# A change to a kernel

A Trainium2 kernel in raw Bass. Each change is traced through the code before it is run; then its result is given, and at the end why.

## The inputs

The reference program's inputs, by name, type and shape:

~~~text
x: float32 [64, 32, 512]
condB_codebook: float32 [64]
itok_Bx16_0_63: int32 [64, 16]
itok_B_207_1644: int32 [64]
L0_cond_weight: float32 [512, 512]
L0_cond_scale_log: float32 [512, 4, 1]
L0_cond_lora_A: float32 [64, 512]
L0_cond_lora_B: float32 [512, 64]
L1_cond_Wq: float32 [4096, 512]
L1_cond_Wk: float32 [1024, 512]
L1_cond_Wv: float32 [1024, 512]
L1_cond_Wo: float32 [512, 4096]
L1_cond_q_norm_w: float32 [128]
L1_cond_k_norm_w: float32 [128]
L1_cond_k_cache: float32 [64, 32, 8, 128]
L1_cond_v_cache: float32 [64, 32, 8, 128]
~~~

## The kernel

This version passes the check below. Parts that the changes do not touch are left out, as marked.

~~~python
import concourse.bass as bass
from concourse import mybir
from concourse.alu_op_type import AluOpType as ALU
from contextlib import ExitStack
ACT = mybir.ActivationFunctionType
AX = mybir.AxisListType
F32 = mybir.dt.float32
F16 = mybir.dt.float16
BF16 = mybir.dt.bfloat16
I32 = mybir.dt.int32
U32 = mybir.dt.uint32
P = 128
B, S, HID = 64, 32, 512
D, HQ, HK = 128, 32, 8
REP = HQ // HK
PAGES, PSIZE, NPP = 64, 32, 16
L = NPP * PSIZE
NKEY = L + S
TILES = B * S // P
BPT = P // S
HALVES = 2
KVH = HK // HALVES
QHH = KVH * REP
IC = HID // P
CH = L // P
UPT = BPT * KVH
GROUPS = KVH + 2
# ... lines 28 to 30 left out
NORMED = [0, 1, 3, 4, 5]
QUERY_GROUPS = len(NORMED) - 1
PPC = P // PSIZE
# ... lines 34 to 37 left out
OWN = QHH
PIECES = (GROUPS + KVH) * 4
PIECE_SLOTS = list(range(1, OWN + 1)) + [UPT * t + sl for t in range(1, TILES) for sl in (1, 8, 13)][:PIECES]
NUM_CHUNK = 8
PASSES = [(c, a, b) for c in range(IC) for a, b in ((0, 0), (0, 1), (1, 0))]
NPASS = len(PASSES)
FIRST_PLAN = dict(
    proj={2 * k + 2 + i: (k, i) for k in range(GROUPS) for i in range(2)},
    squares={2 * k + 3: k for k in NORMED}, scale={2 * k + 4: k for k in NORMED},
    rope={2 * k + 4: k for k in NORMED}, add={2 * k + 5: k for k in NORMED},
    turn={2 * k + 5: k for k in NORMED}, turned={2 * k + 6: k for k in NORMED}, values=7)
TILE_PLAN = dict(
    proj={0: [(0, 0, 8)], 1: [(0, 8, 12), (1, 0, 4)], 2: [(1, 4, 12)], 3: [(2, 0, 8)], 4: [(2, 8, 12)],
          5: [(3, 0, 6)], 6: [(3, 6, 12)], 7: [(4, 0, 6)], 8: [(4, 6, 12)], 9: [(5, 0, 6)], 10: [(5, 6, 12)]},
# ... lines 52 to 58 stand in the diff
SCALE = 1.0 / D ** 0.5
NEG = -1e30
# ... lines 61 to 65 left out
def build(nc, x, codebook, block_table, seqlens, weight, scale_log, lora_A, lora_B,
# ... lines 67 to 77 left out
    wd_d = nc.dram_tensor("weights_split", (GROUPS + KVH, P, 4, 2 * HID), F16).ap()
# ... lines 79 to 82 left out
    with ctx:
# ... lines 84 to 100 left out
        kTn = sb("kTn", [P, 2, 2, KVH * P], F16)
# ... lines 102 to 110 left out
        wsrc = sb("wsrc", [P, 2, HID], F32)
        wdst = sb("wdst", [P, 2, HID], F16)
# ... lines 113 to 115 left out
        split = sb("split", [P, 2, HID], F16)
# ... lines 117 to 119 left out
        rows = sb("rows", [P, HALVES * NB4], U32)
        page_no = sb("page_no", [1, 2 * NUM_CHUNK * NPP], I32)
        ident = sb("ident", [P, P], F32)
# ... lines 123 to 132 left out
        WOp = pb("WOp", [P, 512], F32)
        TRp = pb("TRp", [P, 512], F32)
# ... lines 135 to 145 stand in the diff
            "proj_done", "sq_done", "var_done", "rstd_done", "scaled", "rope_part", "rope_done",
            "tr_done", "tr_hi", "tr_lo", "split_high", "split_low", "keys_turned", "vn_hi", "vn_lo", "y_done", "yin_loaded", "y_stored", "xT_loaded")}
        G = type("G", (), block_sems)
# ... lines 149 to 151 left out
        wsrc_loaded = [G.wsrc_loaded_0, G.wsrc_loaded_1]
# ... lines 153 to 207 left out
        negident = p5[:, 0, :]
# ... lines 209 to 213 left out
        vin = [pf[:, 2048:3072], pf[:, 3072:4096], v5[:, 0, :, :].rearrange("p b n -> p (b n)").bitcast(F32)]
        kst = [pages[:, c0:c0 + 1024].rearrange("p (q h l n) -> p q h l n", q=PPC, h=KVH, l=2) for c0 in (8192, 9216, 14336, 15360)]
        vst = [pages[:, 10240 + 2048 * r:10240 + 2048 * (r + 1)].rearrange("p (f l n) -> p f l n", f=HALVES, l=2) for r in range(2)]
# ... lines 217 to 241 left out
        NC = PAGES // PPC
        NI = NC * HALVES
        with nc.Block() as block:
            def bank_ready(phase, k):
                return (G.pair_sums, 3 * phase + k + 1) if k < 3 else (G.summed, NP * (phase + 1))
            @block.sync
            def _(sp):
# ... lines 249 to 255 stand in the diff
                sp.dma_start(cbc[:, 0:1], codebook[0:NCB - 1].rearrange("(n o) -> n o", o=1)).then_inc(G.codebook_loaded, 16)
                sp.dma_start(cbc[:, 1:2], codebook[1:NCB].rearrange("(n o) -> n o", o=1)).then_inc(G.codebook_loaded, 16)
                sp.dma_start(lB, lora_B.rearrange("(c p) r -> p c r", p=P)).then_inc(G.lora_loaded, 16)
                sp.dma_start(lA, lora_A).then_inc(G.lora_loaded, 16)
                sp.dma_start(slog.rearrange("p (c g) -> p c g", c=4), scale_log.rearrange("(c p) g o -> p c (g o)", p=P)).then_inc(G.loaded, 16)
                sp.dma_start(wgt.rearrange("p (c i) -> p c i", c=4), weight.rearrange("(c p) i -> p c i", p=P)).then_inc(G.weight_loaded, 16)
# ... lines 262 to 268 left out
                sp.dma_start(bt_raw, page_list.to_broadcast([P, B * NPP])).then_inc(G.pages_loaded, 16)
                load(1)
                sp.wait_ge(G.norm_done_first, 1)
                load(2)
                for c in range(NC):
                    for f in range(HALVES):
                        n = HALVES * c + f
# ... lines 276 to 282 stand in the diff
                        load(c + 3)
                sp.wait_ge(G.pages_bounded, 2)
# ... lines 285 to 290 left out
                for done in vst_stored:
                    sp.wait_ge(done, 16 * NC // 2)
# ... lines 293 to 301 left out
            def _(pe):
                def turn(n):
# ... lines 304 to 307 left out
                    for h in range(KVH):
                        m = nc.tensor.matmul(t_bank[n % 3][:, h * P:(h + 1) * P], kin[c % 3][:, (f * KVH + h) * D:(f * KVH + h + 1) * D], ident[:, :],
                                             start=(h == 0), stop=(h == KVH - 1), is_transpose=True)
                    m.then_inc(G.kt_turned, 1)
                def rest(n):
# ... lines 313 to 324 stand in the diff
                    m = nc.tensor.transpose(TRp[0:64, c * P:(c + 1) * P], lB[:, c, :], ident[:, :])
                m.then_inc(G.lora_turned, 1)
                pe.wait_ge(G.lora_copied, 1)
                for c in range(4):
                    if c >= 2:
                        pe.wait_ge(G.delta_done, c - 1)
                    nc.tensor.matmul(PR[:, c % 2, :], lBT[:, c * P:(c + 1) * P], lA, start=True, stop=True).then_inc(G.deltas, 1)
                pe.wait_ge(G.sq_done, 1)
                nc.tensor.matmul(TRp[:, 0:NCB], tiny[0:63, 8:9].to_broadcast([63, P]), ident[0:63, 0:NCB], start=True, stop=True).then_inc(G.jump_turned, 1)
                turn(0)
                turn(1)
                turn(2)
# ... lines 337 to 344 stand in the diff
                    pe.wait_ge(G.diag_done, 2 * (j + 1) if phase == 0 else 2 * NP)
                    for k in range(4):
                        if phase == 1 and j == 0:
                            pe.wait_ge(G.sums_out, k + 1)
                        m = nc.tensor.matmul(q_bank[k], pair_weights[j], mask16[step % RING][:, k * 512:(k + 1) * 512], start=(j == 0), stop=(j == NP - 1))
                        if j == NP - 1 and k < 3:
                            m.then_inc(G.pair_sums, 1)
                    m.then_inc(G.summed, 1)
# ... lines 353 to 361 stand in the diff
                    pe.wait_ge(G.sums_out, 4 + k + 1)
                    nc.tensor.matmul(q_bank[k], joined[0], sums[0][k], start=True, stop=False)
                    nc.tensor.matmul(q_bank[k], joined[1], sums[1][k], start=False, stop=True).then_inc(G.bank_joined, 1)
                for k in range(4):
                    pe.wait_ge(G.weff_done, k + 1)
# ... lines 367 to 374 left out
            def _(a):
                def keys_high(n):
# ... lines 377 to 379 left out
                    nc.scalar.activation(kst[n % 4][:, :, :, 0, :], t_bank[n % 3].rearrange("p (h q n) -> p q h n", h=KVH, q=PPC), ACT.Copy).then_inc(G.kt_hi, 1)
                def keys_low(n):
                    a.wait_ge(G.kt_rest, n + 1)
                    nc.scalar.activation(kst[n % 4][:, :, :, 1, :], t_bank[n % 3].rearrange("p (h q n) -> p q h n", h=KVH, q=PPC), ACT.Copy).then_inc(G.kt_lo, 1)
                def values_high(c):
                    a.wait_ge(vin_loaded[c % 3], 16 * (c // 3 + 1))
# ... lines 386 to 394 stand in the diff
                def sums_out(phase, k):
                    a.wait_ge(*bank_ready(phase, k))
                    nc.scalar.activation(sums[phase][k], q_bank[k], ACT.Copy).then_inc(G.sums_out, 1)
                a.wait_ge(G.lora_turned, 1)
                nc.scalar.activation(lBT, TRp[0:64, :], ACT.Copy).then_inc(G.lora_copied, 1)
                for c in range(4):
                    a.wait_ge(G.deltas, c + 1)
                    nc.scalar.activation(delta[:, c * HID:(c + 1) * HID], PR[:, c % 2, :], ACT.Copy, scale=LORA_SCALE).then_inc(G.delta_done, 1)
# ... lines 403 to 406 left out
                a.wait_ge(G.norm_done_first, 1)
                for phase in range(2):
                    rows_of = norm[64 * phase:64 * phase + 64, :]
                    for half in range(2):
# ... lines 411 to 418 stand in the diff
                    phase, j = divmod(step, NP)
                    if phase == 0 and j + AHEAD < NP:
                        weights_of_pair(j + AHEAD)
                    if phase == 1 and j == 0:
                        for k in range(4):
                            sums_out(0, k)
                    if step == 36:
# ... lines 426 to 428 left out
                        nc.scalar.activation(cs[:, :, 0, :], ak.rearrange("p (t f) -> p t f", t=TILES), ACT.Sin, bias=halfpi, scale=-1.0).then_inc(G.trig_done, 1)
                    if step in (47, 50, 56, 59):
                        place = (47, 50, 56, 59).index(step)
                        w, h8 = place // 2, place % 2
# ... lines 433 to 435 left out
                    if step % 2 == 0 and step // 2 + 2 < NI:
# ... lines 437 to 448 stand in the diff
                for k in range(4):
                    a.wait_ge(G.weff_turned, k + 1)
                    nc.scalar.activation(weT[:, :, 0, k * P:(k + 1) * P], t_bank[(NI + k) % 3].rearrange("p (c n) -> p c n", c=IC), ACT.Copy, scale=WS).then_inc(G.weff_hi, 1)
            @block.vector
            def _(v):
# ... lines 454 to 538 left out
                v.wait_ge(G.loaded, 16)
# ... lines 540 to 555 left out
                v.wait_ge(G.weight_loaded, 16)
                for c in range(4):
                    cols = slice(c * HID, (c + 1) * HID)
                    v.wait_ge(G.delta_done, c + 1)
                    V.tensor_tensor(norm[:, cols], wgt[:, cols], delta[:, cols], ALU.add).then_inc(G.norm_sum, 1)
                for c in range(4):
                    cols = slice(c * HID, (c + 1) * HID)
                    v.wait_ge(G.norm_sum, c + 1)
                    m = V.tensor_tensor(norm[:, cols].rearrange("p (g i) -> p g i", i=P), norm[:, cols].rearrange("p (g i) -> p g i", i=P),
                                        rscale_t[:, 4 * c:4 * c + 4].rearrange("p (g o) -> p g o", o=1).to_broadcast([P, 4, P]), ALU.mult)
                m.then_inc(G.norm_done_first, 1)
                v.wait_ge(G.jump_turned, 1)
                V.tensor_copy(jump2[0:64, :], TRp[0:64, 0:NCB:2])
# ... lines 569 to 574 stand in the diff
                    phase, j = divmod(step, NP)
                    if step >= RING:
                        v.wait_ge(G.summed, step - RING + 1)
                    if j == 0:
                        v.wait_ge(rows_paired[phase], 2 * 16)
# ... lines 580 to 585 stand in the diff
                        v.wait_ge(G.mask_table, 16)
                        V.tensor_copy(seq_colf, seq_col).then_inc(G.mask_table, 1)
# ... lines 588 to 590 left out
                def weff_low(k):
                    v.wait_ge(G.weff_hi, k + 1)
                    V.scalar_tensor_tensor(weT[:, :, 1, k * P:(k + 1) * P], t_bank[(NI + k) % 3].rearrange("p (c n) -> p c n", c=IC), WS,
                                           weT[:, :, 0, k * P:(k + 1) * P], ALU.mult, ALU.subtract).then_inc(G.weff_lo, 1)
                for k in range(4):
                    c0, c1 = k * 512, (k + 1) * 512
                    a_ = acc[:, c0:c1]
                    v.wait_ge(G.bank_joined, k + 1)
                    V.scalar_tensor_tensor(a_, q_bank[k], base, norm[:, c0:c1], ALU.add, ALU.subtract).then_inc(G.weff_chain, 1)
                    v.wait_ge(G.weff_chain, 3 * k + 1)
                    V.tensor_tensor(a_, a_, norm[:, c0:c1], ALU.add).then_inc(G.weff_chain, 1)
                    v.wait_ge(G.weff_chain, 3 * k + 2)
                    V.tensor_tensor(a_.rearrange("p (g i) -> p g i", i=P), a_.rearrange("p (g i) -> p g i", i=P),
                                    scale_t[:, 4 * k:4 * k + 4].rearrange("p (g o) -> p g o", o=1).to_broadcast([P, 4, P]), ALU.mult).then_inc(G.weff_chain, 1)
                    v.wait_ge(G.weff_chain, 3 * k + 3)
                    V.tensor_tensor(a_, a_, delta[:, c0:c1], ALU.add).then_inc(G.weff_done, 1)
# ... lines 607 to 671 left out
        def load_numbers(sp, chunk):
            first = 2 + chunk * NUM_CHUNK
            n = min(NUM_CHUNK, HALVES * B - first)
            place = chunk % 2 * NUM_CHUNK
            sp.dma_start(page_no[0:1, place * NPP:(place + n) * NPP], page_row[:, first * NPP:(first + n) * NPP]).then_inc(G.numbers_loaded, 16)
        def load_pages(sp, numbers, buf, which=range(NPP)):
# ... lines 678 to 686 left out
        def load_new_values(sp, tile):
            for place, part in enumerate((0, 1, 0)):
                sp.dma_start(v5[place * S:(place + 1) * S, tile % 2, :, :], vn_d[tile % 2, part].rearrange("(b p) n -> p b n", b=BPT)).then_inc(v5_loaded[tile % 2], 16)
        def load_xT(sp, tile):
            sp.dma_start(xT[:, :, :, :].rearrange("p c l n -> p (c l n)"), xT_d[tile % TILES]).then_inc(G.xT_loaded, 16)
        def load_table(sp, tile):
            sp.dma_start(rope_s[:, :], rope_d[tile % TILES]).then_inc(G.table_loaded, 16)
# ... lines 694 to 703 stand in the diff
            sp.dma_start(Wt[:, :].rearrange("p (c n) -> p c n", c=IC * 2)[:, :, GROUP_COL[k]:GROUP_COL[k] + HID], wd_d[k].rearrange("p c (l n) -> p (c l) n", l=2)).then_inc(wt_loaded[k], 16)
        def load_output_group(sp, g):
            sp.dma_start(WoT[:, 4 * g:4 * g + 4, :, :].rearrange("p c l n -> p (c l n)"), wd_d[GROUPS + g].rearrange("p c n -> p (c n)")).then_inc(wot_loaded[g], 16)
# ... lines 707 to 709 left out
        def first_block():
# ... lines 711 to 728 left out
            with nc.Block() as block:
# ... lines 730 to 859 left out
                def _(a):
# ... lines 861 to 884 left out
                    def scale_heads(k):
                        m_ = norm_no(k)
                        a.wait_ge(G.rstd_done, 2 * (m_ + 1))
                        for j in range(4):
                            m = nc.scalar.activation(qn[:, m_ % 2, j * D:(j + 1) * D], bank(k)[:, j * D:(j + 1) * D], ACT.Copy,
                                                     scale=rstd[m_ % 2][:, j:j + 1])
# ... lines 891 to 978 left out
                def _(g):
                    def root(k):
                        m_ = norm_no(k)
                        g.wait_ge(G.var_done, m_ + 1)
                        nc.gpsimd.tensor_scalar(rstd[m_ % 2], var[m_ % 2], 1.0 / D, EPS * WS * WS, ALU.mult, ALU.add).then_inc(G.rstd_done, 1)
# ... lines 984 to 1003 left out
        def tile_block(tts, proj, wo):
            NT = len(tts)
            NU = UPT * NT
            NB = BPT * NT
            FLUSH = 4
            plan = TILE_PLAN
# ... lines 1010 to 1019 stand in the diff
            def bank(k):
# ... lines 1021 to 1025 left out
            with nc.Block() as block:
                def rotated(tt, k, part):
                    nt = 1 - tt
# ... lines 1029 to 1032 left out
                def _(sp):
# ... lines 1034 to 1040 left out
                    load_numbers(sp, 1)
                    load_table(sp, 1)
# ... lines 1043 to 1049 stand in the diff
                        if batch < NB:
                            chunk, place = divmod(batch - 2, NUM_CHUNK)
                            if place == 0 and chunk >= 1:
                                sp.wait_ge(G.numbers_loaded, 16 * chunk)
                                if 2 + (chunk + 1) * NUM_CHUNK < NB:
                                    load_numbers(sp, chunk + 1)
                            numbers = page_numbers(chunk % 2 * NUM_CHUNK + place)
# ... lines 1057 to 1067 stand in the diff
                                load_piece(sp, own)
                                own += 1
# ... lines 1070 to 1072 left out
                            sp.wait_ge(G.qk_done, KVH * (past + 1))
                        if batch < NB:
                            for part in (range(0, 5), range(5, 10), range(10, NPP)):
                                load_pages(sp, numbers, batch % KBUFS, part)
                                if own < OWN + 2 and (past >= 0 or own < 4):
                                    sp.wait_ge(G.w_turned, own - 1)
                                    load_piece(sp, own)
# ... lines 1080 to 1088 stand in the diff
                            if ti >= 1:
                                sp.wait_ge(G.pv_done, UPT * ti)
# ... lines 1091 to 1098 left out
                        if ti == TILES - 2:
                            for k in ((0, 1), (2, 3), (4, 5), ())[b]:
                                sp.wait_ge(G.w_stored, 16 * 4 * (k + 1))
                                sp.wait_ge(G.proj_done, GROUPS * ti + k + 1)
                                load_group(sp, k)
                        if ti == TILES:
                            for g, parts in (((), (), ((0, 4),), ((1, 6), (2, 7), (3, 9)))[b]):
                                sp.wait_ge(G.w_stored, 16 * PIECES)
                                sp.wait_ge(G.wo_part, NWO * wo.index(ti) + parts)
                                load_output_group(sp, g)
                    for buf in range(KBUFS):
                        sp.wait_ge(k_loaded[buf], 16 * NPP * sum(n % KBUFS == buf for n in range(2, NB)))
# ... lines 1111 to 1115 left out
                def _(pe):
                    c5_out = Op[:, P:2 * P]
                    def scores(u):
                        tt, b, h, par = unit(u)
# ... lines 1120 to 1144 left out
                    def values(u):
                        tt, b, h, par = unit(u)
# ... lines 1147 to 1162 left out
                        nc.tensor.matmul(o, v5[:, tt, b, h * D:(h + 1) * D], p5[:, u % 2, :], start=False, stop=True).then_inc(G.pv_done, 1)
                    def project(ti, tt, k, m0, m1):
# ... lines 1165 to 1176 left out
                        for i in range(m0, m1):
                            c, xl, wl = PASSES[i]
                            m = nc.tensor.matmul(bank(k), xT[:, c, xl, :], Wp[:, c, wl, GROUP_COL[k]:GROUP_COL[k] + HID], start=(i == 0), stop=(i == NPASS - 1))
                        if m1 == NPASS:
                            m.then_inc(G.proj_done, 1)
                    def turn_rotated(ti, k, sl):
                        m_ = norm_no(ti, k)
# ... lines 1184 to 1204 stand in the diff
                        if first == 0 and n >= 1:
                            pe.wait_ge(G.y_done, n)
                        if ready or first == 0:
                            pe.wait_ge(G.o_lo, ready or UPT * ti)
                        if first == 0 and ti == 1:
                            pe.wait_ge(G.w_lo, OWN)
# ... lines 1211 to 1216 left out
                        m.then_inc(G.wo_part, 1)
                    for s, tt, sl in slots:
# ... lines 1219 to 1222 left out
                        if ti in proj:
                            for k, m0, m1 in plan["proj"].get(sl, ()):
                                project(ti, tt, k, m0, m1)
                        late = sl in plan["proj"]
                        if ti in wo and sl in plan["wo"] and not late:
                            output(ti, tt, *plan["wo"][sl])
# ... lines 1229 to 1231 left out
                            turn_new(s - 2)
                        if ti in wo and sl in plan["wo"] and late:
# ... lines 1234 to 1240 stand in the diff
                            turn_probs(s - 2)
                        if s > NU:
                            group = s - NU - 1
                            output(NT, tts[0], 4 * group, 4 * group + 4, NU - KVH + 1 + group)
# ... lines 1245 to 1247 left out
                    for group in (2, 3):
                        output(NT, tts[0], 4 * group, 4 * group + 4, NU - KVH + 1 + group)
                @block.scalar
                def _(a):
                    c5_out = Op[:, P:2 * P]
                    def new_probs(u):
# ... lines 1254 to 1256 left out
                        nc.scalar.activation(p5[:, u % 2, :], c5_out, ACT.Copy).then_inc(G.p5_done, 1)
                    def probs_high(u):
# ... lines 1259 to 1261 left out
                        nc.scalar.activation(pts[:, u % 2, 0, :], PTp[:, :], ACT.Copy).then_inc(G.pt_hi, 1)
                    def exps(u):
# ... lines 1264 to 1266 left out
                        nc.scalar.activation(masked[:, u % 3, :], masked[:, u % 3, :], ACT.Exp, bias=nmax[u % 2], scale=-1.0, accum_out=psum_row[u % 2]).then_inc(G.exp_done, 1)
                    def o_high(u):
                        tt, b, h, par = unit(u)
# ... lines 1270 to 1287 left out
                    def scale_heads(ti, k):
# ... lines 1289 to 1292 left out
                        for j in range(4):
                            m = nc.scalar.activation(qn[:, m_ % 2, j * D:(j + 1) * D], bank(k)[:, j * D:(j + 1) * D], ACT.Copy,
                                                     scale=rstd[m_ % 2][:, j:j + 1])
                        m.then_inc(G.scaled, 1)
                    def new_values(ti, tt):
# ... lines 1298 to 1300 left out
                        nc.scalar.activation(vn[:, 0, :], bank(2), ACT.Copy, scale=1.0 / WS).then_inc(G.vn_hi, 1)
                    def rotated_high(ti, tt, k):
                        if k == 0:
                            a.wait_ge(G.rope_done, norm_no(ti, k) + 1)
                            if ti >= 1:
                                a.wait_ge(G.keys_turned, 16 * ti)
                            nc.scalar.activation(split[:, 0, :], qr[:, norm_no(ti, k) % 2, :], ACT.Copy).then_inc(G.split_high, 1)
                            return
                        a.wait_ge(G.tr_done, turn_no(ti, k) + 1)
# ... lines 1310 to 1319 stand in the diff
                            o_high(s - 4)
                        if s >= 3:
                            new_probs(s - 3)
                        if ti in proj and sl in plan["turned"]:
                            rotated_high(ti, tt, plan["turned"][sl])
                        if s - 1 in piece_at:
                            piece_high(piece_at[s - 1])
# ... lines 1327 to 1329 left out
                        if ti in proj:
                            if sl in plan["scale"]:
                                scale_heads(ti, plan["scale"][sl])
                            if sl in plan["squares"]:
# ... lines 1334 to 1342 stand in the diff
                            new_probs(s - 3)
                        if s - 2 < NU:
                            probs_high(s - 2)
                @block.vector
                def _(v):
                    V = nc.vector
                    def maxima(u):
                        tt, b, h, par = unit(u)
# ... lines 1351 to 1361 left out
                    def probs_low(u):
                        v.wait_ge(G.pt_hi, u + 1)
                        V.tensor_tensor(pts[:, u % 2, 1, :], PTp[:, :], pts[:, u % 2, 0, :], ALU.subtract).then_inc(G.pt_lo, 1)
# ... lines 1365 to 1369 left out
                    def o_low(u):
                        tt, b, h, par = unit(u)
# ... lines 1372 to 1377 left out
                    def rotate(ti, tt, k):
# ... lines 1379 to 1383 left out
                        if m_ >= 2 and kb == 0:
                            v.wait_ge(G.split_low, before + 1)
# ... lines 1386 to 1398 left out
                    def rotated_low(ti, tt, k):
                        if k == 0:
                            v.wait_ge(G.split_high, ti + 1)
                            V.tensor_tensor(split[:, 1, :], qr[:, norm_no(ti, k) % 2, :], split[:, 0, :], ALU.subtract).then_inc(G.split_low, 1)
# ... lines 1403 to 1406 left out
                        V.tensor_tensor(dst, src, high, ALU.subtract).then_inc(G.tr_lo, 1)
                    def new_values_low(ti, tt):
                        v.wait_ge(G.vn_hi, ti + 1)
                        V.scalar_tensor_tensor(vn[:, 1, :], bank(2), 1.0 / WS, vn[:, 0, :], ALU.mult, ALU.subtract).then_inc(G.vn_lo, 1)
                    def residual(ti):
                        n = wo.index(ti)
                        v.wait_ge(G.wo_part, NWO * (n + 1) if ti < NT else NWO * n + QHH // 4)
                        v.wait_ge(G.yin_loaded, 16 * (n + 1))
# ... lines 1415 to 1421 stand in the diff
                            normalise(s - 1)
                        if s >= 4:
                            o_low(s - 4)
                        maxima(s)
                        if ti in proj:
                            if sl in plan["turned"]:
                                rotated_low(ti, tt, plan["turned"][sl])
                            if sl == plan["values_low"]:
# ... lines 1430 to 1448 left out
                def _(g):
                    def root(ti, k):
                        m_ = norm_no(ti, k)
                        g.wait_ge(G.var_done, m_ + 1)
                        nc.gpsimd.tensor_scalar(rstd[m_ % 2], var[m_ % 2], 1.0 / D, EPS * WS * WS, ALU.mult, ALU.add).then_inc(G.rstd_done, 1)
# ... lines 1454 to 1459 left out
                    def new_columns(u):
# ... lines 1461 to 1467 left out
                        nc.gpsimd.tensor_tensor(n5[:, u % 2, 2 * S:3 * S], new, n5[:, u % 2, 0:S], ALU.subtract).then_inc(G.n5_done, 1)
                    for s, tt, sl in slots:
                        ti = s // UPT
                        if ti in proj and sl in plan["root"]:
                            root(ti, plan["root"][sl])
                        if s >= 1:
                            new_columns(s - 1)
                        if ti in proj and sl in plan["add"]:
                            add_rotated(ti, plan["add"][sl])
                        m, place = divmod(s - 3, KVH)
# ... lines 1478 to 1484 stand in the diff
                        g.wait_ge(v_loaded[par], 16 * CH * sum(n % 2 == par for n in range(2, NB)))
# ... lines 1486 to 1488 left out
        tile_block([t % 2 for t in range(ALL_TILES)], proj=range(ALL_TILES - 1), wo=range(1, ALL_TILES + 1))
# ... lines 1490 to 1509 left out
~~~

## The check

Each version is built for the chip and then run in the instruction-level simulator with its race detector on. The run must end, and the outputs must be finite and agree with the reference within bounds. A version can fail by a data race, a semaphore race, a deadlock, NaN or inf, wrong values, a read of memory that it has not written, or a refusal by the build. The simulator fills memory that was never written with NaN and refuses most reads of bytes that still belong to an earlier tile.

## Change 1, to the kernel above

~~~diff
--- before.py
+++ after.py
@@ -52,7 +52,7 @@
     squares={1: 0, 3: 1, 6: 3, 8: 4, 10: 5}, values=5, values_low=6,
     root={2: 0, 4: 1, 7: 3, 9: 4, 11: 5}, scale={2: 0, 4: 1, 7: 3, 9: 4, 11: 5},
     rope={3: 0, 5: 1, 8: 3, 10: 4, 12: 5}, add={4: 0, 6: 1, 9: 3, 11: 4, 13: 5},
-    keys=14, turn={6: 1, 10: 3, 12: 4, 14: 5}, turned={6: 0, 7: 1, 11: 3, 13: 4, 15: 5},
+    turn={6: 1, 10: 3, 12: 4, 14: 5}, turned={6: 0, 7: 1, 11: 3, 13: 4, 15: 5},
     wo={4: (0, 1), 7: (1, 2), 8: (2, 3), 9: (3, 4), 11: (4, 7), 12: (7, 9), 13: (9, 12), 14: (12, 14), 15: (14, 16)})
 WS = 64.0
 EPS = 1e-6
@@ -135,11 +135,11 @@
         PR = pb("PR", [P, 2, 512], F32)
         block_sems = {n: sem(n) for n in (
             "loaded", "codebook_loaded", "tables_loaded", "positions", "angles", "abs_done", "trig_done", "table_part", "table_done", "bank_summed", "weff_turned", "weff_hi", "weff_lo", "const_done", "chain_v", "chain_g", "chain_a", "pe_done", "evac_hi", "evac_lo", "jump_turned", "x_first", "stage_first", "stage_loaded_0", "stage_loaded_1",
-            "table_loaded", "wsrc_loaded_0", "wsrc_loaded_1", "w_turned", "w_hi", "w_lo", "w_stored", "wo_part",
+            "table_loaded", "wsrc_loaded_0", "wsrc_loaded_1", "w_turned", "w_hi", "w_lo", "w_stored", "w_moved", "wo_part",
             "wt_loaded_0", "wt_loaded_1", "wt_loaded_2", "wt_loaded_3", "wt_loaded_4", "wt_loaded_5", "wot_loaded_0", "wot_loaded_1", "wot_loaded_2", "wot_loaded_3", "x_loaded_0", "x_loaded_1", "x_loaded_2", "x_loaded_3", "xa_done", "xa_hi", "xa_lo", "mm_done", "x1_done", "xb_done", "xb_hi", "xb_lo", "x1_stored_0", "x1_stored_1", "xT_stored_0", "xT_stored_1", "table_stored",
             "k_loaded_0", "k_loaded_1", "k_loaded_2", "v_loaded_0", "v_loaded_1", "numbers_loaded",
             "mask_loaded_0", "mask_loaded_1", "mask_table", "mask_stored", "mask16_done", "diag_done", "summed", "kin_0", "kin_1", "kin_2", "vin_0", "vin_1", "vin_2", "kt_turned", "kt_hi", "kt_lo", "v_hi", "v_lo",
-            "kst_0", "kst_1", "kst_2", "kst_3", "kt_rest", "v_rest", "lora_loaded", "weight_loaded", "pages_loaded", "lora_turned", "lora_copied", "deltas", "delta_done", "norm_sum", "norm_done_first", "steps_ready", "rows_paired_0", "rows_paired_1", "pair_sums", "sums_out", "bank_joined", "vst_0", "vst_1", "weff_done", "weff_chain",
+            "kst_0", "kst_1", "kst_2", "kst_3", "kt_rest", "v_rest", "v_lo_second", "lora_loaded", "weight_loaded", "pages_loaded", "lora_turned", "lora_copied", "deltas", "delta_done", "norm_sum", "norm_done_first", "steps_ready", "rows_paired_0", "rows_paired_1", "pair_sums", "sums_out", "bank_joined", "vst_0", "vst_1", "weff_done", "weff_chain",
             "qk_done", "max_done", "exp_done", "rinv_done", "norm_done",
             "n5_high", "n5_done", "c5_done", "p5_done", "v5_loaded_0", "v5_loaded_1", "pages_bounded", "pages_stored", "vn_stored", "v5_zero",
             "pt_done", "pt_hi", "pt_lo", "pv_done", "o_hi", "o_lo",
@@ -249,7 +249,8 @@
                 def load(c):
                     if c >= 3:
                         sp.wait_ge(G.kt_turned, 2 * (c - 2))
-                        sp.wait_ge(G.v_lo, 2 * (c - 2))
+                        sp.wait_ge(G.v_lo, c - 2)
+                        sp.wait_ge(G.v_lo_second, c - 2)
                     sp.dma_start(kin[c % 3], k_chunks[c]).then_inc(kin_loaded[c % 3], 16)
                     sp.dma_start(vin[c % 3], v_chunks[c]).then_inc(vin_loaded[c % 3], 16)
                 sp.dma_start(cb_raw, codebook.rearrange("(o n) -> o n", o=1).to_broadcast([P, NCB])).then_inc(G.codebook_loaded, 16)
@@ -276,7 +277,8 @@
                         sp.wait_ge(G.kt_lo, n + 1)
                         sp.dma_start(kT_d[f * PAGES + PPC * c:f * PAGES + PPC * (c + 1), :, :].rearrange("q d x -> d q x"),
                                      kst[n % 4].rearrange("p q h l n -> p q (h l n)")).then_inc(kst_stored[n % 4], 16)
-                    sp.wait_ge(G.v_lo, 2 * (c + 1))
+                    sp.wait_ge(G.v_lo, c + 1)
+                    sp.wait_ge(G.v_lo_second, c + 1)
                     sp.dma_start(v_d[c * P * HALVES:(c + 1) * P * HALVES, :].rearrange("(p f) x -> p f x", f=HALVES),
                                  vst[c % 2].rearrange("p f l n -> p f (l n)")).then_inc(vst_stored[c % 2], 16)
                     if c + 3 < NC:
@@ -313,12 +315,12 @@
                     pe.wait_ge(G.kt_hi, n + 1)
                     nc.tensor.matmul(t_bank[n % 3].rearrange("p (h q n) -> p h q n", h=KVH, q=PPC), negident,
                                      kst[n % 4][:, :, :, 0, :].rearrange("p q h n -> p h q n"), start=False, stop=True, skip_group_check=True).then_inc(G.kt_rest, 1)
-                def values_rest(c, f):
+                def values_rest(c):
                     pe.wait_ge(G.v_hi, c + 1)
-                    if c + f >= 1:
-                        pe.wait_ge(G.v_lo, 2 * c + f)
-                    nc.tensor.matmul(TRp[:, :], ident[:, :], vin[c % 3][:, f * HID:(f + 1) * HID], start=True, stop=False)
-                    nc.tensor.matmul(TRp[:, :], negident, vst[c % 2][:, f, 0, :], start=False, stop=True).then_inc(G.v_rest, 1)
+                    if c >= 1:
+                        pe.wait_ge(G.v_lo, c)
+                    nc.tensor.matmul(TRp[:, :], ident[:, :], vin[c % 3][:, 0:HID], start=True, stop=False)
+                    nc.tensor.matmul(TRp[:, :], negident, vst[c % 2][:, 0, 0, :], start=False, stop=True).then_inc(G.v_rest, 1)
                 pe.wait_ge(G.lora_loaded, 2 * 16)
                 pe.wait_ge(G.const_done, 2)
                 for c in range(4):
@@ -337,8 +339,7 @@
                 pe.wait_ge(G.const_done, 3)
                 rest(0)
                 pe.wait_ge(G.steps_ready, 1)
-                values_rest(0, 0)
-                values_rest(0, 1)
+                values_rest(0)
                 for step in range(STEPS):
                     phase, j = divmod(step, NP)
                     pe.wait_ge(G.mask16_done, step + 1)
@@ -353,9 +354,7 @@
                     if step % 2 == 0 and step // 2 + 1 < NI:
                         rest(step // 2 + 1)
                     if step % 4 == 2 and step // 4 + 1 < NC:
-                        values_rest(step // 4 + 1, 0)
-                    if step % 4 == 0 and 1 <= step // 4 < NC:
-                        values_rest(step // 4, 1)
+                        values_rest(step // 4 + 1)
                     if step % 2 == 1 and step // 2 + 3 < NI:
                         turn(step // 2 + 3)
                 for k in range(4):
@@ -386,9 +385,9 @@
                     if c >= 2:
                         a.wait_ge(vst_stored[c % 2], 16 * (c // 2))
                     nc.scalar.activation(vst[c % 2][:, :, 0, :], vin[c % 3].rearrange("p (f n) -> p f n", f=HALVES), ACT.Copy).then_inc(G.v_hi, 1)
-                def values_low(c, f):
-                    a.wait_ge(G.v_rest, 2 * c + f + 1)
-                    nc.scalar.activation(vst[c % 2][:, f, 1, :], TRp[:, :], ACT.Copy).then_inc(G.v_lo, 1)
+                def values_low(c):
+                    a.wait_ge(G.v_rest, c + 1)
+                    nc.scalar.activation(vst[c % 2][:, 0, 1, :], TRp[:, :], ACT.Copy).then_inc(G.v_lo, 1)
                 def weights_of_pair(j):
                     nc.scalar.activation(pair_weights[j][:, 0:P // 2], stacked[:, 0:P // 2], ACT.Copy, scale=jump2[:, j:j + 1]).then_inc(G.diag_done, 1)
                     nc.scalar.activation(pair_weights[j][:, P // 2:P], stacked[:, 0:P // 2], ACT.Copy, scale=jump2_lo[:, j:j + 1]).then_inc(G.diag_done, 1)
@@ -411,8 +410,7 @@
                         a.dma_start(pair_rows[phase][64 * half:64 * half + 64, :], rows_of).then_inc(rows_paired[phase], 16)
                 a.wait_ge(G.steps_ready, 1)
                 a.wait_ge(G.const_done, 4)
-                values_low(0, 0)
-                values_low(0, 1)
+                values_low(0)
                 for j in range(AHEAD):
                     weights_of_pair(j)
                 for step in range(STEPS):
@@ -437,12 +435,10 @@
                         keys_high(step // 2 + 2)
                     if step % 2 == 1 and step // 2 + 1 < NI:
                         keys_low(step // 2 + 1)
-                    if step % 4 == 1 and 1 <= step // 4 < NC:
-                        values_low(step // 4, 1)
                     if step % 4 == 1 and step // 4 + 1 < NC:
                         values_high(step // 4 + 1)
                     if step % 4 == 3 and step // 4 + 1 < NC:
-                        values_low(step // 4 + 1, 0)
+                        values_low(step // 4 + 1)
                 for k in range(4):
                     sums_out(1, k)
                 a.wait_ge(G.table_stored, 64)
@@ -569,6 +565,10 @@
                 link(V.tensor_copy(jump2[64:128, :], TRp[64:128, 1:NCB:2]))
                 link(V.tensor_copy(jump2_hi, jump2))
                 V.tensor_tensor(jump2_lo, jump2, jump2_hi, ALU.subtract).then_inc(G.steps_ready, 1)
+                def second_low(c):
+                    v.wait_ge(G.v_hi, c + 1)
+                    V.tensor_tensor(vst[c % 2][:, 1, 1, :], vin[c % 3][:, HID:2 * HID], vst[c % 2][:, 1, 0, :], ALU.subtract).then_inc(G.v_lo_second, 1)
+                second_low(0)
                 for step in range(6):
                     angles(step)
                 for step in range(STEPS):
@@ -580,6 +580,8 @@
                     V.tensor_scalar(mask16[step % RING], pair_rows[phase], thr2[:, j:j + 1], None, ALU.is_gt).then_inc(G.mask16_done, 1)
                     if step in (1, 3):
                         angles(6 + step // 2)
+                    if step % 4 == 3 and step // 4 + 1 < NC:
+                        second_low(step // 4 + 1)
                     if 38 <= step <= 52 and step % 2 == 0:
                         tables((step - 38) // 2)
                     if step == 54:
@@ -694,10 +696,15 @@
         def load_piece(sp, p):
             half, q = (0, p + 4 * GROUPS) if p < OWN else (1, p - OWN)
             sp.dma_start(wsrc[:, p % 2, :].rearrange("p (c n) -> p c n", c=4), weight_source(half, q // 4)[:, :, q % 4 * P:(q % 4 + 1) * P]).then_inc(wsrc_loaded[p % 2], 16)
+        def far_turned(p):
+            return wsrc[:, p % 2, :].bitcast(F16)
+        def turn_far_piece(sp, p):
+            sp.dma_start(far_turned(p).rearrange("p (c n) -> p c n", c=8), wdst[:, :, :].rearrange("p l n -> p (l n)"), transpose=True).then_inc(G.w_moved, 16)
         def store_piece(sp, p):
-            sp.dma_start(wd_d[(p - OWN) // 4, :, (p - OWN) % 4, :], wdst[:, :, :].rearrange("p l n -> p (l n)")).then_inc(G.w_stored, 16)
-        def piece_bank(p):
-            return WOp[:, :] if p < OWN else TRp[:, :]
+            sp.wait_ge(G.w_moved, 16 * (p - OWN + 1))
+            sp.dma_start(wd_d[(p - OWN) // 4, :, (p - OWN) % 4, :], far_turned(p)).then_inc(G.w_stored, 16)
+        def piece_source(p):
+            return WOp[:, :] if p < OWN else wsrc[:, p % 2, :]
         def piece_dest(p, part):
             return WoT[:, p, part, :] if p < OWN else wdst[:, part, :]
         def load_group(sp, k):
@@ -1010,10 +1017,6 @@
             slots = [(s, tts[s // UPT], s % UPT) for s in range(UPT * NT)]
             NWO = len(plan["wo"])
             piece_at = {g: p for p, g in enumerate(PIECE_SLOTS)}
-            def pieces_before(slot):
-                return sum(g < slot for g in piece_at)
-            def turns_before(slot):
-                return sum(UPT * t + sl < slot for t in proj for sl in plan["turn"])
             def unit(u):
                 tt = tts[u // UPT]
                 return tt, (u % UPT) // KVH, u % KVH, (u // KVH) % 2
@@ -1043,7 +1046,7 @@
                     load_y(0)
                     load_piece(sp, 0)
                     load_piece(sp, 1)
-                    pieces, own = OWN, 2
+                    pieces, stored, loaded, own = OWN, OWN, OWN, 2
                     for batch in range(2, NB + 1):
                         past = batch - KBUFS
                         ti, b = divmod(past, BPT)
@@ -1057,11 +1060,13 @@
                         if past >= 0:
                             sp.wait_ge(G.max_done, KVH * (past + 1))
                             load_mask(sp, past + 2)
+                            while loaded < min(stored, OWN + PIECES - 2):
+                                sp.wait_ge(G.w_stored, 16 * (loaded - OWN + 1))
+                                load_piece(sp, loaded + 2)
+                                loaded += 1
                             while pieces < OWN + PIECES and PIECE_SLOTS[pieces] + 2 <= KVH * (past + 1):
                                 sp.wait_ge(G.w_lo, pieces + 1)
-                                store_piece(sp, pieces)
-                                if pieces + 2 < OWN + PIECES:
-                                    load_piece(sp, pieces + 2)
+                                turn_far_piece(sp, pieces)
                                 pieces += 1
                             if own < OWN + 2:
                                 sp.wait_ge(G.w_turned, own - 1)
@@ -1080,9 +1085,14 @@
                                     own += 1
                         if past < 0:
                             continue
+                        while stored < pieces:
+                            store_piece(sp, stored)
+                            stored += 1
                         if b == 0 and ti - 1 in wo:
                             load_y(wo.index(ti - 1) + 1)
                         if b == 1 and ti + 1 < NT:
+                            sp.wait_ge(G.split_low, ti + 1)
+                            sp.dma_start(kTn[:, (ti + 1) % 2, :, :].rearrange("p l (h n) -> p (l h) n", h=KVH), split[:, :, :].rearrange("p l n -> p (l n)"), transpose=True).then_inc(G.keys_turned, 16)
                             sp.wait_ge(G.vn_lo, ti + 1)
                             store_new_values(sp, ti + 1)
                         if b == 2 and ti + 1 < NT:
@@ -1184,21 +1194,15 @@
                         pe.wait_ge(G.rope_done, m_ + 1)
                         if turn_no(ti, k) >= 1:
                             pe.wait_ge(G.tr_lo, turn_no(ti, k))
-                        turned = pieces_before(UPT * ti + sl)
-                        if turned:
-                            pe.wait_ge(G.w_lo, turned)
                         for c in range(4):
                             m = nc.tensor.transpose(TRp[:, c * P:(c + 1) * P], qr[:, m_ % 2, c * P:(c + 1) * P], ident[:, :])
                         m.then_inc(G.tr_done, 1)
                     def turn_piece(p):
-                        turns = turns_before(PIECE_SLOTS[p]) if p >= OWN else 0
                         pe.wait_ge(wsrc_loaded[p % 2], 16 * (p // 2 + 1))
-                        if turns:
-                            pe.wait_ge(G.tr_lo, turns)
                         if p >= 1:
                             pe.wait_ge(G.w_lo, p)
                         for c in range(4):
-                            m = nc.tensor.transpose(piece_bank(p)[:, c * P:(c + 1) * P], wsrc[:, p % 2, c * P:(c + 1) * P], ident[:, :])
+                            m = nc.tensor.transpose(WOp[:, c * P:(c + 1) * P], wsrc[:, p % 2, c * P:(c + 1) * P], ident[:, :])
                         m.then_inc(G.w_turned, 1)
                     def output(ti, tt, first, last, ready=0):
                         n = wo.index(ti)
@@ -1234,7 +1238,7 @@
                             output(ti, tt, *plan["wo"][sl])
                         if ti in proj and sl in plan["turn"]:
                             turn_rotated(ti, plan["turn"][sl], sl)
-                        if s in piece_at:
+                        if s in piece_at and piece_at[s] < OWN:
                             turn_piece(piece_at[s])
                     for s in range(NU, NU + FLUSH - 1):
                         if s - 2 < NU:
@@ -1310,10 +1314,13 @@
                         src, dst = rotated(tt, k, 0)
                         nc.scalar.activation(dst, src, ACT.Copy).then_inc(G.tr_hi, 1)
                     def piece_high(p):
-                        a.wait_ge(G.w_turned, p + 1)
+                        if p < OWN:
+                            a.wait_ge(G.w_turned, p + 1)
+                        else:
+                            a.wait_ge(wsrc_loaded[p % 2], 16 * (p // 2 + 1))
                         if p > OWN:
-                            a.wait_ge(G.w_stored, 16 * (p - OWN))
-                        nc.scalar.activation(piece_dest(p, 0), piece_bank(p), ACT.Copy, scale=WS).then_inc(G.w_hi, 1)
+                            a.wait_ge(G.w_moved, 16 * (p - OWN))
+                        nc.scalar.activation(piece_dest(p, 0), piece_source(p), ACT.Copy, scale=WS).then_inc(G.w_hi, 1)
                     for s, tt, sl in slots:
                         ti = s // UPT
                         if s >= 4:
@@ -1334,9 +1341,6 @@
                                 squares(ti, plan["squares"][sl])
                             if sl == plan["values"]:
                                 new_values(ti, tt)
-                            if sl == plan["keys"]:
-                                a.wait_ge(G.split_low, ti + 1)
-                                a.dma_start(kTn[:, 1 - tt, :, :].rearrange("p l (h n) -> p (l h) n", h=KVH), split[:, :, :].rearrange("p l n -> p (l n)"), transpose=True).then_inc(G.keys_turned, 16)
                     for s in range(NU, NU + FLUSH):
                         o_high(s - 4)
                         if s - 3 < NU:
@@ -1415,7 +1419,7 @@
                         V.scalar_tensor_tensor(y[:, :], WOp[:, :], 1.0 / WS, y[:, :], ALU.mult, ALU.add).then_inc(G.y_done, 1)
                     def piece_low(p):
                         v.wait_ge(G.w_hi, p + 1)
-                        V.scalar_tensor_tensor(piece_dest(p, 1), piece_bank(p), WS, piece_dest(p, 0), ALU.mult, ALU.subtract).then_inc(G.w_lo, 1)
+                        V.scalar_tensor_tensor(piece_dest(p, 1), piece_source(p), WS, piece_dest(p, 0), ALU.mult, ALU.subtract).then_inc(G.w_lo, 1)
                     for s, tt, sl in slots:
                         ti = s // UPT
                         if s >= 1:
@@ -1478,7 +1482,7 @@
                         if 1 <= m < NB - 1:
                             if place == 0:
                                 g.wait_ge(G.pv_done, KVH * m)
-                            for c in ((0, 1), (2,), (3,), ())[place]:
+                            for c in ((0, 1), (2, 3), (), ())[place]:
                                 gather(m + 1, c)
                     new_columns(NU - 1)
                     for par in range(2):
~~~

### Trace

1. The diff, hunk by hunk.
- `TILE_PLAN`: drops `keys=14`.
- Semaphores: adds `w_moved` and `v_lo_second`.
- SP first block: `v_lo` now counts one per chunk; `v_lo_second` is waited in `load` and before the `v_d` store.
- PE `values_rest(c)` and ACT `values_low(c)`: half 0 only, through `TRp`.
- DVE `second_low(c)`: writes `vst[c % 2][:, 1, 1, :]`.
- `far_turned`, `turn_far_piece`, `store_piece`, `piece_source`: far pieces (p ≥ OWN = 16) are split from `wsrc` into `wdst`, DMA-transposed back into `wsrc`, then stored to `wd_d`.
- `pieces_before` and `turns_before` are removed, with the PE waits that used them.
- SP tile loop: counters `stored`, `loaded`; the `kTn` transpose moves from ACT to SP at `b == 1`.
- PE `turn_piece` runs only for p < 16, into `WOp`.
- `piece_high` gets new waits; `piece_low` reads `piece_source`.
- GpSimd: gathers regrouped as (0,1), (2,3).

2. Value counts. NC = 64/4 = 16. PE `values_rest(c)` waits `v_hi ≥ c+1` and `v_lo ≥ c`, so ACT has read `TRp` for c−1. ACT waits `v_rest ≥ c+1`. `values_high(c)` sits at step 4c−3, `values_rest(c)` at 4c−2, both low parts at 4c−1. The last chunk, c = 15, lands at step 59, and both counters reach 16. `load(3)` waits for 1 on each counter, which covers every reader of `vin[0]`. These match.

3. `second_low(c)`. It reads `vst[..][:, 1, 0, :]` and `vin` after `v_hi ≥ c+1`. `values_high` has itself waited `vin_loaded` and, for c ≥ 2, `vst_stored`, so the write to the low half follows the earlier store. Both inputs are SBUF on all 128 partitions. Can DVE stall PE in a cycle? `values_high(c)` needs `load(c)`, which needs the low parts of c−3, issued ten steps earlier. `values_high(0)` is in left-out lines. No cycle shows.

4. `TRp` in the tile block. Far pieces no longer use it, so the dropped `w_lo` and `tr_lo` waits guarded nothing that remains. `turn_rotated` keeps `tr_lo`, and `turn_piece` keeps `w_lo ≥ p` for `WOp`.

5. Far-piece timing. PIECES = 40, and `PIECE_SLOTS[16:]` = 17, 24, 29, 33, 40, 45, 49, and on. SP turns p once slot+2 ≤ 4(past+1).
- p=16 turns and stores at past 4; p=17 at past 6; p=18 at past 7; p=19 at past 8; p=20 at past 10.
- `load_piece(18)` is issued at past 5, `19` at past 7, `20` at past 8, `21` at past 9.
- The load of 19 follows `max_done ≥ 32`, and its use is `piece_high(19)` at ACT slot 34. `maxima(31)` needs nothing from slot 34.
- The load of 20 follows `max_done ≥ 36`, used at slot 41; the load of 21 follows `max_done ≥ 40`, used at slot 46.
- `piece_high(19)` waits `w_moved ≥ 48`, which comes from the turn at past 7, issued after `w_lo ≥ 19` from about slot 31.
- The load loop ends at `loaded = 54`, having loaded piece 55, the last. The tightest case has its load issued in time.

6. `wsrc` and `wdst` hazards. `turn_far_piece(p)` waits `w_lo ≥ p+1`, so ACT and DVE have finished reading `wsrc[p % 2]` and writing `wdst`. `store_piece` waits `w_moved ≥ 16(p−15)`. `piece_high(p+1)` rewrites `wdst` only after `w_moved ≥ 16(p−15)`. `load_piece(p+2)` waits `w_stored ≥ 16(p−15)`. Is the load of 17 safe? It waits `w_turned ≥ 16`, which PE still reaches with pieces 0 to 15.

7. Can different increments meet these waits? The Trainium skill, "DMA: Bandwidth & Descriptors", says two DMAs in flight on one semaphore can fill each other's count. Far slots are at least 4 apart, so one piece turns per iteration. Turn p+1 needs `w_lo ≥ p+2`, which follows ACT's wait on turn p. For `w_stored`, SP waits for store p in the next iteration before issuing store p+1, as long as `loaded < 54`. Stores 54 and 55 lack that wait and may overlap. The printed waits after them are `16·4·(k+1)` at ti = 14 and `16·PIECES` at ti = 16. For k ≤ 5 the targets are at most 384, while SP has already waited up to 608, and 640 is the full total. Piece 55 sits at slot 225, past 56, which is ti = 14, b = 0, so a wait for 64 executes while the count climbs far above it. It is already met on SP's own history.

8. Layout of the far transpose. The source is `wdst` as [128, 1024] fp16 in order (l, c, n). The destination is 2048 bytes of `wsrc`, viewed as [p, 8, 128], at offset 0 or 2048. This has the form of the `kTn` transpose, where block j of the destination is the transpose of source block j. The result is ordered (l, c, n) with partitions swapped per block, the same as PE-transposing four blocks and splitting into `wdst[:, l, :]`. Scaling by `WS` and splitting are elementwise, so they commute with the transpose. The skill's DMA page requires a 2-byte dtype, an SBUF destination and SP or ACT as issuer, and all three hold. `wd_d[k, :, q, :]` is 1024 fp16, which matches.

9. Transpose streams. The same page warns that transposes from two queues corrupt each other. Both printed DMA transposes now issue from SP, one stream. Transposes in the first block are in left-out lines.

10. The moved `kTn` write. At past = 4ti+1, SP has waited `max_done ≥ 16ti+8`, then `split_low ≥ ti+1`, produced at slot 6 of tile ti. The destination is `kTn[:, (ti+1) % 2]`, equal to `1 - tt`. Its last readers are tile ti−1's units. PE `scores` are covered by `qk_done ≥ 4(past+1)` and by `max_done`. If the reader is elsewhere, such as GpSimd `new_columns`, the lines are left out. The count: `proj` is ti < NT−1, the same set as `ti + 1 < NT`, so the total is unchanged. ACT's `keys_turned ≥ 16·ti` still guards `split`. One such DMA is in flight at a time, since the next needs `split_low`, which follows that wait. The write moves from slot 14 to about slot 8, still after the older `split_low` condition.

11. Gather regrouping. Chunk 3 moves one slot earlier, still after `pv_done ≥ KVH·m` at place 0 on the same queue. The number of gathers is unchanged. The body of `gather` is left out.

12. Weighing. No printed count disagrees, and no wait is left without a producer. The riskiest new access is the DMA transpose into `wsrc[:, p % 2, :]`, closed before by `sp.wait_ge(G.w_lo, pieces + 1)` and after by `sp.wait_ge(G.w_stored, 16 * (loaded - OWN + 1))`. Residual risk lies in the earlier `kTn` write and in the last two `w_stored` increments, which lack that wait. The version is expected to pass.

Verdict before the run: it passes the check (chance of passing: 77 in 100).

### Result

The version passed the check. It also gave the right result on a Trainium2 chip.

## Why change 1 passed

A near version failed with a data race:

~~~text
RaceCondition: Serialization hazard (transpose DMA then transpose DMA): the earlier instruction completes at semaphore $132 >= 32 and engine Activation has only waited for $132 >= 16 when the current instruction issues; two descriptor streams (different issuing engines or SWDGE queues) may have crossbar transposes in flight at the same time. On trn2 both complete with status ok while whole source rows can land in the wrong columns of both destinations. Make that engine wait for the value the earlier instruction completes at, its full completion count: a smaller count, or waiting only until the earlier instruction has issued, is not enough.
Earlier instruction:
[cut]
~~~

From that version to this one:

~~~diff
--- before.py
+++ after.py
@@ -53,5 +53,5 @@
     root={2: 0, 4: 1, 7: 3, 9: 4, 11: 5}, scale={2: 0, 4: 1, 7: 3, 9: 4, 11: 5},
     rope={3: 0, 5: 1, 8: 3, 10: 4, 12: 5}, add={4: 0, 6: 1, 9: 3, 11: 4, 13: 5},
-    keys=12, turn={6: 1, 10: 3, 12: 4, 14: 5}, turned={6: 0, 7: 1, 11: 3, 13: 4, 15: 5},
+    turn={6: 1, 10: 3, 12: 4, 14: 5}, turned={6: 0, 7: 1, 11: 3, 13: 4, 15: 5},
     wo={4: (0, 1), 7: (1, 2), 8: (2, 3), 9: (3, 4), 11: (4, 7), 12: (7, 9), 13: (9, 12), 14: (12, 14), 15: (14, 16)})
 WS = 64.0
@@ -1092,4 +1092,6 @@
                             load_y(wo.index(ti - 1) + 1)
                         if b == 1 and ti + 1 < NT:
+                            sp.wait_ge(G.split_low, ti + 1)
+                            sp.dma_start(kTn[:, (ti + 1) % 2, :, :].rearrange("p l (h n) -> p (l h) n", h=KVH), split[:, :, :].rearrange("p l n -> p (l n)"), transpose=True).then_inc(G.keys_turned, 16)
                             sp.wait_ge(G.vn_lo, ti + 1)
                             store_new_values(sp, ti + 1)
@@ -1340,7 +1342,4 @@
                             if sl == plan["values"]:
                                 new_values(ti, tt)
-                            if sl == plan["keys"]:
-                                a.wait_ge(G.split_low, ti + 1)
-                                a.dma_start(kTn[:, 1 - tt, :, :].rearrange("p l (h n) -> p (l h) n", h=KVH), split[:, :, :].rearrange("p l n -> p (l n)"), transpose=True).then_inc(G.keys_turned, 16)
                     for s in range(NU, NU + FLUSH):
                         o_high(s - 4)
~~~

The riskiest spot is the pair of crossbar transposes in the tile loop: the new `turn_far_piece` transpose from `wdst` into `wsrc`, and the `kTn` transpose from `split`. The deciding rule comes from the message, and the Trainium skill, "DMA: Bandwidth & Descriptors", agrees: transposes from two descriptor streams must not be in flight together, and the later one must wait for the earlier one's full completion count. The skill counts all transposes issued from SP as one stream.

The protecting line is `sp.dma_start(kTn[:, (ti + 1) % 2, :, :]..., transpose=True)` under `b == 1`, which puts both transposes on SP.

The near version kept `a.dma_start(kTn[:, 1 - tt, :, :]..., transpose=True)` on ACT, with `keys=12`. The message names Activation as the later issuer and is cut before either instruction is named, but the printed numbers fit `w_moved` as the likely $132. Piece 17 has slot 24, and SP turns it at past 6, after `max_done ≥ 28`, completing at 32. ACT's keys transpose of tile 1 sits at slot 16 + 12 = 28. By then ACT has waited only `w_moved ≥ 16`, in `piece_high(17)` at slot 25; the wait for 32 comes in `piece_high(18)` at slot 30.

The original kernel held the same ACT line safely, because PE turned the far pieces and no second printed transpose stream existed.

The trace in hindsight. Step 9 decided it: both printed DMA transposes issue from SP. Step 4's "Far pieces no longer use it" closed the dropped `TRp` waits.

Step 3 rested on left-out lines for `values_high(0)`. Step 9 did so for first-block transposes, step 10 for the readers of `kTn`, and step 11 for the body of `gather`. Step 8 took the transpose layout by analogy with the `kTn` transpose.

The simulator pass settles the earlier `kTn` write and the unserialised last two `w_stored` increments for the checker. The correct result on the chip confirms the layout for that run.

To carry over. When a change adds a DMA with `transpose=True`, list every other transposing DMA with its issuing engine. Either all come from one engine, or the later engine has waited for the earlier transpose's full completion count at the slot where it issues.
